# A change to a kernel

A Trainium2 kernel in raw Bass. Each change is traced through the code before it is run; then its result is given, and at the end why.

## The inputs

From the reference program:

~~~python
kernel_name = 'mk_perceiver_d2_seqx_r4_b8f390'
~~~

The reference program's inputs, by name, type and shape:

~~~text
x: float32 [16, 64, 256]
ctx_1024: float32 [16, 1601, 256]
mask_BxS_ik1: int32 [16, 64]
L0_xattn_Wq: float32 [256, 256]
L0_xattn_bq: float32 [256]
L0_xattn_Wk: float32 [256, 256]
L0_xattn_bk: float32 [256]
L0_xattn_Wv: float32 [256, 256]
L0_xattn_bv: float32 [256]
L0_xattn_Wfc: float32 [256, 256]
L0_xattn_bfc: float32 [256]
L0_attn_W_DQ: float32 [128, 16]
L0_attn_W_UQ: float32 [16, 128]
L0_attn_W_DKV: float32 [256, 16]
L0_attn_W_UKV: float32 [32, 256]
L0_attn_W_QR: float32 [64, 16]
L0_attn_W_KR: float32 [64, 16]
L0_attn_W_O: float32 [16, 16]
L0_attn_q_norm_w: float32 [16]
L0_attn_k_norm_w: float32 [16]
L0_ffn_tile_sigs: float32 [8, 32]
L0_ffn_W: float32 [8, 256, 256]
L0_ffn_b: float32 [8, 256]
L1_xattn_Wq: float32 [256, 256]
L1_xattn_bq: float32 [256]
L1_xattn_Wk: float32 [256, 256]
L1_xattn_bk: float32 [256]
L1_xattn_Wv: float32 [256, 256]
L1_xattn_bv: float32 [256]
L1_attn_W_in: float32 [2056, 256]
L1_attn_conv_w: float32 [512, 1, 4]
L1_attn_conv_b: float32 [512]
L1_attn_A_log: float32 [8, 64]
L1_attn_D: float32 [8]
L1_attn_dt_bias: float32 [8]
L1_attn_W_out: float32 [256, 512]
L1_ffn_gate_w: float32 [64, 256]
L1_ffn_gate_bias: float32 [64]
L1_ffn_We_gate: float32 [64, 256, 128]
L1_ffn_We_up: float32 [64, 256, 128]
L1_ffn_We_down: float32 [64, 128, 256]
L1_ffn_Ws_gate: float32 [256, 128]
L1_ffn_Ws_up: float32 [256, 128]
L1_ffn_Ws_down: float32 [128, 256]
~~~

## The kernel

This version passes the check below. Parts that the changes do not touch are left out, as marked.

~~~python
import math
from contextlib import ExitStack
import numpy as np
import concourse.bass as bass
from concourse import mybir
F32 = mybir.dt.float32
I32 = mybir.dt.int32
BF16 = mybir.dt.bfloat16
ALU = mybir.AluOpType
ACT = mybir.ActivationFunctionType
AX = mybir.AxisListType.X
ds = bass.ds
P = 128
B, S, D = 16, 64, 256
T = B * S
NT = T // P
DH = D // P
NK = 1601
KC = NK // P
# ... lines 20 to 27 left out
E, FE = 64, 128
# ... lines 29 to 32 left out
def bc(ap, axis, n):
    shape = list(ap.shape)
    shape.insert(axis, n)
    return ap.unsqueeze(axis).broadcast_to(shape)
def wait(eng, sem, value):
    if isinstance(value, int) and value <= 0:
        return
    eng.wait_ge(sem, value)
def perceiver(nc, a, out):
    with ExitStack() as ctx:
        def sb(name, shape, dt=F32, own=ctx, side="left"):
            return own.enter_context(nc.sbuf_tensor(name, shape, dt, side=side))
        def sem(name, own=ctx):
            return own.enter_context(nc.semaphore(name))
        ps = ctx.enter_context(nc.psum_tensor("ps", [P, 8, 512], F32))
        xt = sb("xt", [P, NT, D])
        xn = sb("xn", [P, NT, D])
        xnT = sb("xnT", [P, DH, T])
        ident = sb("ident", [P, P])
# ... lines 52 to 58 left out
        y_rows = nc.dram_tensor("y_rows", (P * P + T * 8, D), F32).ap()
        s_x = sem("x_loaded")
# ... lines 61 to 65 left out
        s_tr = sem("ln_tile_transposed")
        s_cp = sem("ln_xnT_copied")
        ln_done, ln_groups = [0], [0]
        def plan_norm(*ends):
            r, g0 = ln_done[0], ln_groups[0]
            ln_done[0] += 1
            ln_groups[0] += len(ends)
            return r, g0, tuple(zip((0,) + ends[:-1], ends))
        def norm_stats(p):
            nc.vector.bn_stats(stats[:, ds(p, 1), :].rearrange("p o x -> p (o x)"), xt[:, ds(p, 1), :].rearrange("p o d -> p (o d)"))
        def norm_moments(dve, plan, g, counted=0):
            a_, b_ = plan[2][g]
            for j in range(max(a_, counted), b_):
                nc.vector.bn_stats(stats[:, j, :], xt[:, j, :])
            dve.drain()
            for j in range(a_, b_):
                nc.vector.bn_aggr(mv[:, j, :], stats[:, j, :])
            dve.drain()
            nc.vector.tensor_scalar_add(vare[:, a_:b_], mv[:, a_:b_, 1], 1e-5).then_inc(s_stat, 1)
        def norm_roots(pool, plan, g):
            a_, b_ = plan[2][g]
            pool.wait_ge(s_stat, plan[1] + g + 1)
            nc.gpsimd.tensor_tensor(rstd[:, a_:b_], vare[:, a_:b_], neghalf[:, 0:b_ - a_], ALU.pow).then_inc(s_rstd, 1)
        def norm_apply(dve, plan, g):
            dve.wait_ge(s_rstd, plan[1] + g + 1)
# ... lines 91 to 110 stand in the diff
            def put(self, name, shape, src, dt=F32):
                t = sb("w_" + name, shape, dt, own=self.own, side=self.side)
                self.loads.append((t[:], src, self.s))
                return t
            def plain(self, name, src, dt=F32):
                return self.put(name, list(a[src].shape), a[src], dt)
            def rows(self, name, src):
                n = a[src].shape[0] // P
                return self.put(name, [P, n, a[src].shape[1]], a[src].rearrange("(h p) e -> p h e", h=n))
            def on_all(self, name, src):
                return self.put(name, [P, a[src].shape[0]], a[src].partition_broadcast(P))
# ... lines 122 to 148 stand in the diff
                          a["ctx_T"][ds(q * 4, 4), :, :].rearrange("x p k -> p x k")).then_inc(s[u], 16)
        def load_rows(eng, q, u, ctxN, s):
            eng.dma_start(ctxN[:, u, :, 0:KC, :].rearrange("p b c d -> p b (c d)"),
                          a["ctx_1024"][ds(q * 2, 2), 0:KC * P, :].rearrange("b (p c) d -> p b (c d)", c=KC)
                          ).then_inc(s[u], 16)
            eng.dma_start(ctxN[0:KR, u, :, KC, :],
                          a["ctx_1024"][ds(q * 2, 2), KC * P:NK, :].rearrange("b p d -> p b d")).then_inc(s[u], 16)
# ... lines 156 to 167 stand in the diff
        s_ex = sem("x_exp_done")
        s_pt = sem("x_probs_transposed")
        s_pca = sem("x_probsT_copied_act")
        s_pcv = sem("x_probsT_copied_dve")
        s_pv = sem("x_pv_done")
# ... lines 173 to 187 stand in the diff
            r = x_done[0]
            p0 = r * NT
# ... lines 190 to 254 stand in the diff
            ssum = own("ssum", [P, 2])
            rsum = own("rsum", [P, 2])
            groups = [(0, 4), (4, 8), (8, 12), (12, 13)]
            with nc.Block(no_gpsimd_drain=True) as block:
                def pe_scores(pe, p, u, q):
                    wait(pe, s_qc, (p + p0) + 1)
                    pe.wait_ge(s_ctxT[u], q * 16 + rt + 16)
                    wait(pe, s_ex, (p + p0))
# ... lines 263 to 268 left out
                    mm.then_inc(s_sc, 1)
                def pe_transposes(pe, p, u):
                    pe.wait_ge(s_ex, (p + p0) + 1)
                    for g, (c0, c1) in enumerate(groups):
                        if g < 2:
                            wait(pe, s_pca if g == 0 else s_pcv, 2 * (p + p0))
                        else:
                            pe.wait_ge(s_pca if g == 2 else s_pcv, 2 * (p + p0) + 1)
                        for c in range(c0, c1):
                            k = P if c < KC else KR
                            src = prob[:, u, c:KC * P:KC] if c < KC else prob[:, u, KC * P:NK]
                            mm = pe.transpose(ps[0:k, 4 + g % 2, (c - c0) * P:(c - c0 + 1) * P], src, ident[:])
                        mm.then_inc(s_pt, 1)
                def pe_pv(pe, p, u, q):
                    pe.wait_ge(s_pca, 2 * (p + p0) + 2)
                    pe.wait_ge(s_pcv, 2 * (p + p0) + 2)
                    pe.wait_ge(s_ctx[u], q * 32 + rr + 32)
                    wait(pe, s_un, (p + p0))
                    if not (isinstance(p, int) and p < 2):
                        pe.wait_ge(s_res, p + p0 - 1)
# ... lines 289 to 291 left out
                            mm = pe.matmul(ps[64 * b:64 * b + 64, 6, 0:D], pT[0:k, u, c, 64 * b:64 * b + 64],
                                           ctxN[0:k, u, b, c, :], start=c == 0, stop=c == NC_ - 1)
                    mm.then_inc(s_pv, 1)
# ... lines 295 to 350 stand in the diff
                    step(2, 0, 1, 0)
                    with pe.Fori(1, NT // 2 - 1) as i:
# ... lines 353 to 359 stand in the diff
                    norm_turn(pe, following, 0, 2)
# ... lines 361 to 367 stand in the diff
                    if prep:
                        prep.values(pe)
                    norm_turn(pe, following, 4, 6)
                    if prep:
                        prep.scores(pe)
                    norm_turn(pe, following, 6, NT)
                def vec_max(dve, p, u):
                    dve.wait_ge(s_sc, (p + p0) + 1)
# ... lines 376 to 379 left out
                    nc.vector.tensor_tensor(nb[:, u:u + 1], rowc[:, ds(p, 1)], en[:, u:u + 1], ALU.subtract).then_inc(s_mx, 1)
                def copy_group(eng, op, p, u, g, s):
                    c0, c1 = groups[g]
                    eng.wait_ge(s_pt, 4 * (p + p0) + g + 1)
                    if not (isinstance(p, int) and p < 2):
                        wait(eng, s_pv, (p + p0) - 1)
# ... lines 386 to 388 left out
                def vec_norm(dve, p, u):
                    dve.wait_ge(s_pv, (p + p0) + 1)
                    if not (isinstance(p, int) and p < 2):
                        wait(dve, s_ut, (p + p0) - 1)
# ... lines 393 to 395 left out
                def vec_residual(dve, p):
                    dve.wait_ge(s_omm, p + p0 + 1)
# ... lines 398 to 403 stand in the diff
                        nc.vector.memset(neghalf[:], -0.5)
# ... lines 405 to 437 stand in the diff
                        step(i * 2 + 2, 0)
                    if prep:
                        prep.constants(dve)
# ... lines 441 to 452 left out
                def act_exp(act, p, u):
                    act.wait_ge(s_mx, (p + p0) + 1)
                    if not (isinstance(p, int) and p < 2):
                        wait(act, s_pt, 4 * (p + p0) - 4)
                        wait(act, s_un, (p + p0) - 1)
                    nc.scalar.activation(prob[:, u, :], ps[:, 0:4, :].rearrange("p a n -> p (a n)")[:, 0:NK], ACT.Exp,
                                         bias=nb[:, u:u + 1], scale=1.0 / 16, accum_out=ssum[:, u:u + 1]).then_inc(s_ex, 1)
# ... lines 460 to 500 stand in the diff
                    norm_copies(act, following, 6, NT)
                @block.gpsimd
# ... lines 503 to 521 stand in the diff
                    norm_roots(pool, following, 1)
                @block.sync
                def _(sp):
                    def step(p, u, last=False):
                        if not last:
                            sp.wait_ge(s_sc, (p + p0) + 1)
                            load_columns(sp, p + 2, u, ctxT, s_ctxT)
                        if not (isinstance(p, int) and p < 1):
                            sp.wait_ge(s_pv, (p + p0))
# ... lines 531 to 540 left out
        def weights_latent(st):
            W = Weights(st, sem("latent_weights_loaded"))
# ... lines 543 to 553 left out
        def latent_preparation(w, st, sem):
# ... lines 555 to 663 left out
        def latent_and_ffn(w, prep, x1, sem):
# ... lines 665 to 675 left out
            def latent_attention():
                st = ExitStack()
                own = lambda name, shape, dt=F32: sb("la_" + name, shape, dt, own=st)
                HT = T // 2
# ... lines 680 to 850 left out
                with nc.Block(no_gpsimd_drain=True) as block:
# ... lines 852 to 861 left out
                    def _(pe):
                        def scores(j):
# ... lines 864 to 873 left out
                            mm.then_inc(s_sc, 1)
# ... lines 875 to 902 left out
                    def _(dve):
                        def soft(j):
                            u = j % 2
                            dve.wait_ge(s_sc, j + 1)
# ... lines 907 to 912 left out
                        def norm(j):
# ... lines 914 to 919 left out
                            nc.vector.tensor_tensor(av[:, u, :, :], o[:, :, 0:HD0], bc(rden[:, u, :], 2, HD0), ALU.mult).then_inc(s_nm, 1)
# ... lines 921 to 936 left out
                    def _(act):
                        for j in range(NT):
# ... lines 939 to 944 left out
                            for g in range(2):
                                act.wait_ge(s_pt, 2 * j + g + 1)
                                nc.scalar.copy(pT[:, u, 4 * g:4 * g + 4, :],
# ... lines 948 to 954 stand in the diff
                yo = sb("ffn_rows", [P, 4, 2, D], F32, own=st)
                yt = xn
                s_wd = sem("ffn_weights_placed_dve")
                s_wa = sem("ffn_weights_placed_act")
                s_wp = sem("ffn_weights_placed_pool")
                s_mm = sem("ffn_product")
                s_bias = sem("ffn_bias_added")
                s_yo = [sem("ffn_rows_copied_act"), sem("ffn_rows_copied_dve")]
# ... lines 963 to 968 left out
                with nc.Block(no_gpsimd_drain=True) as block:
                    def digits_of(eng, u):
                        return eng.value_load(choice[0:1, u // 2:u // 2 + 1], min_val=0, max_val=8 ** 8 - 1)
                    def place(eng, op, u, digits, which, s):
                        wait(eng, s_mm, u - RING + 1)
                        for g in which:
                            t = (digits >> (3 * (4 * (u % 2) + g))) & 7
                            op(wp[:, u % RING, g, :, :], wf[:, ds(t * DH, DH), :]).then_inc(s, 1)
# ... lines 977 to 991 left out
                    def _(pool):
                        pool.wait_ge(s_fw, n_fw)
                        for u in range(0, 16, 2):
# ... lines 995 to 997 left out
                            nc.gpsimd.tensor_tensor(xt[:, u // 2, :], xt[:, u // 2, :], fbias[:], ALU.add).then_inc(s_bias, 1)
                    @block.tensor
                    def _(pe):
                        pe.matmul(ps[:, 7, 0:D], sel[:].rearrange("t b s -> t (b s)"), fb[:], start=True, stop=True).then_inc(s_fb, 1)
                        for u in range(16):
                            pe.wait_ge(s_wd, 2 * u + 2)
                            pe.wait_ge(s_wa, sum(len(by_act(x)) for x in range(u + 1)))
                            pe.wait_ge(s_wp, sum(len(by_pool(x)) for x in range(u + 1)))
                            for h in range(DH):
                                for g in range(4):
                                    s0 = (4 * u + g) % (S // 2)
# ... lines 1009 to 1014 stand in the diff
                            act.wait_ge(s_yo[0], 2 * q + 2)
                            act.wait_ge(s_yo[1], 2 * q + 2)
# ... lines 1017 to 1021 left out
                        for u in range(16):
# ... lines 1023 to 1025 left out
                            if u in (4, 8):
                                take(act, nc.scalar.copy, u // 2 - 2, s_yo[0])
                            if u == 10:
                                move(0)
# ... lines 1030 to 1035 stand in the diff
                        dve.wait_ge(s_fb, 1)
                        nc.vector.tensor_copy(fbias[:], ps[:, 7, 0:D]).then_inc(s_fbc, 1)
                        for u in range(16):
                            if u % 2 == 0:
                                digits = digits_of(dve, u)
                            place(dve, nc.vector.tensor_copy, u, digits, (0, 2), s_wd)
                            if u in (6, 10):
# ... lines 1043 to 1058 stand in the diff
                     cw=W.plain("cw", "L1_attn_conv"), cb=W.plain("cb", "L1_attn_conv_b"), al=W.plain("al", "L1_attn_A_log"),
                     dcol=W.put("dcol", [P, CI], a["L1_attn_D2"][0].partition_broadcast(P)),
                     dcol2=W.put("dcol2", [P, CI], a["L1_attn_D2"][1].partition_broadcast(P)),
                     dtb=W.on_all("dtb", "L1_attn_dt_bias"), c_sel=W.plain("c_sel", "c_segments"), c_lvl=W.plain("c_lvl", "c_levels"))
            w["loaded"], w["loads"] = W.s, 16 * len(W.loads)
            return w, W.loads
        def state_space(w, w_moe, sync_first):
            st = ExitStack()
# ... lines 1067 to 1069 left out
            s_w, n_w = w["loaded"], w["loads"]
# ... lines 1071 to 1082 left out
            PC = 4 * S
# ... lines 1084 to 1109 left out
            s_sc = sem("ss_segments_copied")
# ... lines 1111 to 1525 left out
        def experts(w):
# ... lines 1527 to 1564 left out
            tiles = own("tiles", [P, E])
# ... lines 1566 to 1875 left out
            with nc.Block(no_gpsimd_drain=True) as block:
# ... lines 1877 to 2026 left out
                def _(sp):
# ... lines 2028 to 2037 left out
                    first = whole_fours(sp)
                    second = halves_fours(sp)
# ... lines 2040 to 2056 left out
            with nc.Block(no_gpsimd_drain=True) as block:
                @block.sync
                def _(sp):
# ... lines 2060 to 2062 left out
                    for j in range(NT):
                        src = y_rows[P * P + j * 8 * P:P * P + (j + 1) * 8 * P, :].rearrange("(p k) d -> p (k d)", k=8)
                        if j < NT - 1:
                            sp.dma_start(yg[:, j, :], src).then_inc(s_yg[j], 16)
                        else:
                            sp.dma_start(yg[:, j, 0:4 * D], src[:, 0:4 * D]).then_inc(s_yg[j], 16)
                            sp.dma_start(yg[:, j, 4 * D:8 * D], src[:, 4 * D:8 * D]).then_inc(s_yl2, 16)
# ... lines 2070 to 2081 left out
                def _(act):
                    for j in range(1, NT, 2):
                        for k in range(8):
                            ins = nc.scalar.activation(diag[:, j // 2, k, :], ident[:], ACT.Copy, scale=w8[:, j, k:k + 1])
                        ins.then_inc(s_dg, 1)
                    for j in range(NT):
                        act.wait_ge(s_ya, j + 1)
                        act.dma_start(out.rearrange("(j b) s d -> j (b s) d", b=2)[j], xt[:, j, :]).then_inc(s_out, 16)
                    act.wait_ge(s_out, 16 * NT)
                @block.vector
                def _(dve):
                    for j in range(NT):
                        if j % 2 == 0:
                            dve.wait_ge(s_yg[j], 16)
                            y = yg[:, j, :].rearrange("p (k d) -> p k d", k=8)
                            for k in range(8):
                                ins = nc.vector.scalar_tensor_tensor(xt[:, j, :], y[:, k, :], w8[:, j, k:k + 1], xt[:, j, :], ALU.mult, ALU.add)
                                dve.drain()
                        else:
                            dve.wait_ge(s_ws, j // 2 + 1)
                            ins = nc.vector.tensor_tensor(xt[:, j, :], xt[:, j, :], ps[:, j // 2, 0:D], ALU.add)
                        ins.then_inc(s_ya, 1)
            st.close()
        lat = ExitStack()
        w_la, loads_la = weights_latent(lat)
        used, signals = [], ExitStack()
        def passing(name):
            used.append(signals.enter_context(nc.semaphore(name)))
            return used[-1]
# ... lines 2111 to 2121 stand in the diff
            load_columns(sp, 1, 1, bufs0[1], s_ctxT)
            load_rows(sp, 1, 1, bufs0[0], s_ctx)
        cross_attention("x0", w_x0, True, bufs0, x0_first, lambda sp: issue(sp, loads_la), prep)
        x0.close()
        x1 = ExitStack()
        def x1_memory():
            bufs1 = context_buffers("x1", x1)
            w_x1, loads_x1 = weights_x1(x1)
            def first(sp):
                issue(sp, loads_x1)
                load_columns(sp, 0, 0, bufs1[1], s_ctxT)
                load_rows(sp, 0, 0, bufs1[0], s_ctx)
            def second(sp):
# ... lines 2135 to 2141 stand in the diff
        def x1_second(sp):
# ... lines 2143 to 2149 stand in the diff
        w_moe, loads_moe = weights_moe(moe)
        state_space(w_mix, w_moe, lambda sp: issue(sp, loads_moe))
        mix.close()
        experts(w_moe)
        moe.close()
def _constants():
# ... lines 2156 to 2168 left out
    for l in range(LV):
        w = 32 >> l
        mid = tc // (2 * w) * 2 * w + w - 1
        right = tc > mid
# ... lines 2173 to 2243 left out
~~~

## The check

Each version is built for the chip and then run in the instruction-level simulator with its race detector on. The run must end, and the outputs must be finite and agree with the reference within bounds. A version can fail by a data race, a semaphore race, a deadlock, NaN or inf, wrong values, a read of memory that it has not written, or a refusal by the build. The simulator fills memory that was never written with NaN and refuses most reads of bytes that still belong to an earlier tile.

## Change 1, to the kernel above

~~~diff
--- before.py
+++ after.py
@@ -91,20 +91,22 @@
             for j in range(*plan[2][g]):
                 nc.vector.tensor_scalar(xn[:, j, :], xt[:, j, :], mv[:, j, 0:1], rstd[:, j:j + 1],
                                         ALU.subtract, ALU.mult).then_inc(s_xn, 1)
-        def norm_turn(pe, plan, j0, j1):
+        def norm_turn(pe, plan, j0, j1, place=None):
             r = plan[0]
             for j in range(j0, j1):
                 pe.wait_ge(s_xn, r * NT + j + 1)
-                wait(pe, s_cp, r * NT + j - 3 if j > 3 else 0)
+                wait(pe, s_cp, r * NT + j - 3 if j > 3 and not place else 0)
+                bank, col = place(j) if place else (j % 4, 0)
                 for h in range(DH):
-                    mm = pe.transpose(ps[:, j % 4, h * P:(h + 1) * P], xn[:, j, h * P:(h + 1) * P], ident[:])
+                    mm = pe.transpose(ps[:, bank, col + h * P:col + (h + 1) * P], xn[:, j, h * P:(h + 1) * P], ident[:])
                 mm.then_inc(s_tr, 1)
-        def norm_copies(act, plan, j0, j1):
+        def norm_copies(act, plan, j0, j1, place=None):
             r = plan[0]
             for j in range(j0, j1):
-                act.wait_ge(s_tr, r * NT + j + 1)
+                act.wait_ge(s_tr, r * NT + (j | 1 if place else j) + 1)
+                bank, col = place(j) if place else (j % 4, 0)
                 nc.scalar.copy(xnT[:, :, j * P:(j + 1) * P],
-                               ps[:, j % 4, 0:D].rearrange("p (h t) -> p h t", h=DH)).then_inc(s_cp, 1)
+                               ps[:, bank, col:col + D].rearrange("p (h t) -> p h t", h=DH)).then_inc(s_cp, 1)
         class Weights:
             def __init__(self, own, s, side="left"):
                 self.own, self.s, self.loads, self.side = own, s, [], side
@@ -122,27 +124,76 @@
         def issue(eng, loads):
             for dst, src, s in loads:
                 eng.dma_start(dst, src).then_inc(s, 16)
+        def joined_weights(l, w, r, banks, st, side):
+            wq, wk, bq, bk = (w[k] for k in ("wq", "wk", "bq", "bk"))
+            b_turn, b_joined, b_small = banks
+            class joined:
+                turned = sb(l + "turned", [P, DH, D], own=st, side=side)
+                small = sb(l + "joined_biases", [P, D + 3], own=st, side=side)
+                def pe_turn(pe, src, bank):
+                    for h in range(DH):
+                        for g in range(DH):
+                            mm = pe.transpose(ps[:, bank, g * D + h * P:g * D + (h + 1) * P], src[:, h, g * P:(g + 1) * P], ident[:])
+                    mm.then_inc(s_wt, 1)
+                def pe_join(pe, right, bank):
+                    for h in range(DH):
+                        for g in range(DH):
+                            mm = pe.matmul(ps[:, bank, h * D:(h + 1) * D], joined.turned[:, g, h * P:(h + 1) * P], right[:, g, :],
+                                           start=g == 0, stop=g == DH - 1)
+                    mm.then_inc(s_wp, 1)
+                def pe_queries(pe):
+                    pe.wait_ge(w["loaded"], w["loads"])
+                    joined.pe_turn(pe, wq, b_turn)
+                    for e in range(DH):
+                        for g in range(DH):
+                            pe.matmul(ps[:, b_small, D + 1 + e:D + 2 + e], wk[:, g, e * P:(e + 1) * P], bq[:, g:g + 1],
+                                      start=g == 0, stop=g == DH - 1)
+                    pe.wait_ge(s_wf, 2 * r + 1)
+                    joined.pe_join(pe, wk, b_joined)
+                def pe_constants(pe):
+                    pe.wait_ge(s_wc, 3 * r + 1)
+                    for g in range(DH):
+                        pe.matmul(ps[:, b_small, 0:D], bk[:, g:g + 1].broadcast_to([P, P]), joined.turned[:, g, :],
+                                  start=g == 0, stop=g == DH - 1)
+                    for g in range(DH):
+                        mm = pe.matmul(ps[:, b_small, D:D + 1], bq[:, g:g + 1].broadcast_to([P, P]), bk[:, g:g + 1],
+                                       start=g == 0, stop=g == DH - 1)
+                    mm.then_inc(s_wp, 1)
+                def act_queries(act):
+                    act.wait_ge(s_wt, 2 * r + 1)
+                    nc.scalar.copy(joined.turned[:].rearrange("p h d -> p (h d)"), ps[:, b_turn, :]).then_inc(s_wf, 1)
+                    act.wait_ge(s_wp, 4 * r + 1)
+                    nc.scalar.copy(joined.small[:, D + 1:D + 3], ps[:, b_small, D + 1:D + 3])
+                    nc.scalar.copy(wq[:].rearrange("p h d -> p (h d)"), ps[:, b_joined, :]).then_inc(s_wc, 1)
+                def act_constants(act):
+                    act.wait_ge(s_wp, 4 * r + 2)
+                    nc.scalar.copy(joined.small[:, 0:D + 1], ps[:, b_small, 0:D + 1]).then_inc(s_wc, 1)
+            return joined
         def weights_x0(st):
             W = Weights(st, sem("x0_query_weights_loaded"))
             W2 = Weights(st, sem("x0_weights_loaded"))
-            w = dict(wq=W.rows("x0_wqT", "L0_xattn_WqT"), bq=W.plain("x0_bq", "L0_xattn_bq"),
-                     wk=W.rows("x0_wk", "L0_xattn_Wk"), bk=W.plain("x0_bk", "L0_xattn_bk"),
-                     maski=W.put("maski", [P, T], a["mask_BxS_ik1"].rearrange("b s -> (b s)").partition_broadcast(P), I32),
-                     maskci=W.plain("maskci", "mask_col", I32),
+            W1 = Weights(st, sem("x0_masks_loaded"))
+            w = dict(wq=W.rows("x0_wqT", "L0_xattn_WqT"), wk=W.rows("x0_wk", "L0_xattn_Wk"),
+                     bq=W.plain("x0_bq", "L0_xattn_bq"), bk=W.plain("x0_bk", "L0_xattn_bk"),
+                     maskci=W1.plain("maskci", "mask_col", I32),
+                     maski=W1.put("maski", [P, T], a["mask_BxS_ik1"].rearrange("b s -> (b s)").partition_broadcast(P), I32),
                      wv=W2.rows("x0_wvT", "L0_xattn_WvT"), wfc=W2.rows("x0_wfcT", "L0_xattn_WfcT"),
                      bv=W2.plain("x0_bv", "L0_xattn_bv"), bout=W2.on_all("x0_bfc", "L0_xattn_bfc"))
             w["maskf"] = w["maski"][:].bitcast(F32)
             w["maskcf"] = w["maskci"][:].bitcast(F32)
             w["negc"] = sb("negc", [P, NT], own=st)
             w["loaded"], w["loads"] = W.s, 16 * len(W.loads)
+            w["loaded1"], w["loads1"] = W1.s, 16 * len(W1.loads)
             w["loaded2"], w["loads2"] = W2.s, 16 * len(W2.loads)
-            return w, W.loads, W2.loads
+            w["joined"] = joined_weights("x0", w, 0, (4, 5, 6), st, "left")
+            return w, W.loads, W1.loads, W2.loads
         def weights_x1(st):
             W = Weights(st, sem("x1_weights_loaded"), "right")
             w = dict(wq=W.rows("x1_wq", "L1_xattn_Wq"), wk=W.rows("x1_wkT", "L1_xattn_WkT"), wv=W.rows("x1_wv", "L1_xattn_Wv"),
                      bq=W.plain("x1_bq", "L1_xattn_bq"), bk=W.plain("x1_bk", "L1_xattn_bk"), bv=None,
                      bout=W.on_all("x1_bv", "L1_xattn_bv"))
             w["loaded"], w["loads"] = w["loaded2"], w["loads2"] = W.s, 16 * len(W.loads)
+            w["joined"] = joined_weights("x1", w, 1, (0, 1, 2), st, "right")
             return w, W.loads
         def load_columns(eng, q, u, ctxT, s):
             eng.dma_start(ctxT[:, u, :, :, :].rearrange("p b h k -> p (b h) k"),
@@ -156,12 +207,13 @@
         s_ctx = [sem(f"ctx_rows_loaded{u}") for u in range(2)]
         s_ctxT = [sem(f"ctx_cols_loaded{u}") for u in range(2)]
         x_done = [0]
-        s_qmm = sem("x_q_product")
-        s_q = sem("x_q_ready")
+        s_wt = sem("x_weight_turned")
+        s_wf = sem("x_weight_copied")
+        s_wp = sem("x_weight_product")
+        s_wc = sem("x_joined_weight_ready")
+        s_bo = sem("x0_out_bias_ready")
         s_q2mm = sem("x_qk_product")
-        s_qb = sem("x_q_dot_bk")
         s_q2 = sem("x_qk_ready")
-        s_rc = sem("x_constants_ready")
         s_qc = sem("x_qcur_ready")
         s_sc = sem("x_scores_done")
         s_mx = sem("x_max_taken")
@@ -173,15 +225,13 @@
         s_un = sem("x_u_normalised")
         s_ut = sem("x_u_transposed")
         s_uc = sem("x_uT_copied")
-        s_vmm = sem("x_v_product")
-        s_v = sem("x_v_ready")
         s_omm = sem("x_out_product")
         s_res = sem("x_residual_added")
         s_bias = sem("x_out_bias_added")
         def context_buffers(l, own):
             return (sb(l + "ctxN", [P, 2, 2, NC_, D], own=own, side="right"),
                     sb(l + "ctxT", [P, 2, 2, DH, NK], own=own, side="right"))
-        def cross_attention(l, weights, masked, bufs, sync_first, sync_second, prep=None):
+        def cross_attention(l, weights, masked, bufs, sync_first, sync_second, prep=None, arrive=None):
             st = ExitStack()
             rt = x_done[0] * 16 * (NT // 2)
             rr = x_done[0] * 32 * (NT // 2)
@@ -190,65 +240,47 @@
             x_done[0] += 1
             ctxN, ctxT = bufs
             w = weights
-            plan, following = plan_norm(4, 8), plan_norm(6, 8)
+            plan, following = plan_norm(2, NT), plan_norm(6, NT)
             lr = plan[0]
             own = lambda name, shape, dt=F32: sb(l + name, shape, dt, own=st)
             wq, wk, wv, bq, bk, bv = (w[k] for k in ("wq", "wk", "wv", "bq", "bk", "bv"))
             s_w = w["loaded"]
-            QT = xn[:].rearrange("p j d -> p (j d)").rearrange("p (h t) -> p h t", h=DH)
-            Q2T = xnT
+            joined = w["joined"]
+            turned, small = joined.turned, joined.small
+            Q2 = own("Q2", [P, NT, DH, P])
             rowc = own("rowc", [P, NT])
-            def pe_queries(pe, n, banks):
+            def late_place(j):
+                return (4, 6, 7)[j // 2 - 1], j % 2 * D
+            first, second, third = (0, 2), (2, 4), (4, 8)
+            def pe_queries(pe, tiles, place, apart=True):
+                t0, t1 = tiles
                 for e in range(DH):
+                    bank, col = place[e]
                     for h in range(DH):
-                        mm = pe.matmul(ps[:, banks[e], :], wq[:, h, e * P:(e + 1) * P], xnT[:, h, n * 512:(n + 1) * 512],
+                        mm = pe.matmul(ps[:, bank, col:col + (t1 - t0) * P], wq[:, h, e * P:(e + 1) * P], xnT[:, h, t0 * P:t1 * P],
                                        start=h == 0, stop=h == DH - 1)
-                    mm.then_inc(s_qmm, 1)
-            def pe_carried(pe, n, banks):
-                pe.wait_ge(s_q, 4 * r + 2 * n + 2)
+                    if apart or e == DH - 1:
+                        mm.then_inc(s_q2mm, 1)
+            def vec_queries(dve, tiles, place, counts):
+                t0, t1 = tiles
                 for e in range(DH):
-                    for h in range(DH):
-                        mm = pe.matmul(ps[:, banks[e], :], wk[:, h, e * P:(e + 1) * P], QT[:, h, n * 512:(n + 1) * 512],
-                                       start=h == 0, stop=h == DH - 1)
-                    mm.then_inc(s_q2mm, 1)
-            def pe_constants(pe, n, bank):
-                for j in range(4):
-                    for h in range(DH):
-                        mm = pe.matmul(ps[:, bank, j:j + 1], QT[:, h, (4 * n + j) * P:(4 * n + j + 1) * P], bk[:, h:h + 1],
-                                       start=h == 0, stop=h == DH - 1)
-                mm.then_inc(s_qb, 1)
-            def act_queries(act, n, banks):
-                for e in range(DH):
-                    act.wait_ge(s_qmm, 4 * r + 2 * n + e + 1)
-                    nc.scalar.activation(QT[:, e, n * 512:(n + 1) * 512], ps[:, banks[e], :], ACT.Identity,
-                                         bias=bq[:, e:e + 1]).then_inc(s_q, 1)
-            def vec_carried(dve, n, banks):
-                for e in range(DH):
-                    dve.wait_ge(s_q2mm, 4 * r + 2 * n + e + 1)
-                    dst = Q2T[:, e, n * 512:(n + 1) * 512]
+                    bank, col = place[e]
+                    dve.wait_ge(s_q2mm, 5 * r + counts[e])
+                    dst = Q2[:, t0:t1, e, :]
+                    src = ps[:, bank, col:col + (t1 - t0) * P].rearrange("p (j t) -> p j t", j=t1 - t0)
                     if masked:
-                        ins = nc.vector.tensor_tensor(dst, ps[:, banks[e], :], w["maskf"][:, n * 512:(n + 1) * 512], ALU.mult)
+                        ins = nc.vector.scalar_tensor_tensor(dst, src, small[:, D + 1 + e:D + 2 + e],
+                                                             w["maskf"][:, t0 * P:t1 * P].rearrange("p (j t) -> p j t", j=t1 - t0),
+                                                             ALU.add, ALU.mult)
                     else:
-                        ins = nc.vector.tensor_copy(dst, ps[:, banks[e], :])
+                        ins = nc.vector.tensor_scalar(dst, src, small[:, D + 1 + e:D + 2 + e], None, ALU.add)
                     ins.then_inc(s_q2, 1)
-            def vec_constants(dve, n, bank):
-                dve.wait_ge(s_qb, 2 * r + n + 1)
-                tiles = slice(4 * n, 4 * n + 4)
-                if masked:
-                    nc.vector.scalar_tensor_tensor(rowc[:, tiles], ps[:, bank, 0:4], 1.0 / 16, w["maskcf"][:, tiles],
-                                                   ALU.mult, ALU.mult).then_inc(s_rc, 1)
-                    dve.drain()
-                    nc.vector.tensor_tensor(rowc[:, tiles], rowc[:, tiles], w["negc"][:, tiles], ALU.add)
-                    dve.drain()
-                else:
-                    nc.vector.tensor_scalar(rowc[:, tiles], ps[:, bank, 0:4], 1.0 / 16, None, ALU.mult).then_inc(s_rc, 1)
-                    dve.drain()
+            place_first, place_second, place_third = ((4, 0), (5, 0)), ((5, 0), (5, D)), ((4, 0), (5, 0))
             qcur = own("qcur", [P, 2, DH, P])
             prob = own("prob", [P, 2, NK])
             pT = own("pT", [P, 2, NC_, P])
             un = own("un", [P, 2, D])
             UT = own("UT", [P, 2, DH, P])
-            vT = own("vT", [P, 2, DH, P])
             mx = own("mx", [P, 2])
             en = own("en", [P, 2])
             nb = own("nb", [P, 2])
@@ -295,56 +327,61 @@
                 def pe_ut(pe, p, u):
                     pe.wait_ge(s_un, (p + p0) + 1)
                     wait(pe, s_uc, (p + p0))
-                    if masked:
-                        wait(pe, s_v, p)
                     for h in range(DH):
                         mm = pe.transpose(ps[:, 7, h * P:(h + 1) * P], un[:, u, h * P:(h + 1) * P], ident[:])
                     mm.then_inc(s_ut, 1)
-                def pe_v(pe, p, u):
-                    if masked:
-                        if isinstance(p, int) and p == 0:
-                            pe.wait_ge(w["loaded2"], w["loads2"])
-                        pe.wait_ge(s_uc, p + 1)
-                        for e in range(DH):
-                            for h in range(DH):
-                                mm = pe.matmul(ps[:, 7, D + e * P:D + (e + 1) * P], wv[:, h, e * P:(e + 1) * P], UT[:, u, h, :],
-                                               start=h == 0, stop=h == DH - 1)
-                        mm.then_inc(s_vmm, 1)
                 def pe_out(pe, p, u):
-                    if masked:
-                        pe.wait_ge(s_v, p + 1)
-                    else:
-                        pe.wait_ge(s_uc, p + p0 + 1)
-                    src, ww = (vT, w["wfc"]) if masked else (UT, wv)
+                    pe.wait_ge(s_uc, p + p0 + 1)
                     for h in range(DH):
-                        mm = pe.matmul(ps[:, 6, D:2 * D], src[:, u, h, :], ww[:, h, :], start=h == 0, stop=h == DH - 1)
+                        mm = pe.matmul(ps[:, 6, D:2 * D], UT[:, u, h, :], wv[:, h, :], start=h == 0, stop=h == DH - 1)
                     mm.then_inc(s_omm, 1)
+                def pe_join_values(pe):
+                    pe.wait_ge(s_wf, 2)
+                    for g in range(DH):
+                        mm = pe.matmul(ps[:, 6, 0:D], bv[:, g:g + 1].broadcast_to([P, P]), w["wfc"][:, g, :], start=g == 0, stop=g == DH - 1)
+                    mm.then_inc(s_wp, 1)
+                    pe.wait_ge(s_uc, 1)
+                    joined.pe_join(pe, w["wfc"], 7)
+                    pe.wait_ge(s_bo, 1)
                 @block.tensor
                 def _(pe):
                     if r == 0:
                         pe.wait_ge(s_const, 16)
-                    norm_turn(pe, plan, 0, NT)
-                    pe.wait_ge(s_w, w["loads"])
-                    pe.wait_ge(s_cp, lr * NT + NT)
-                    pe_queries(pe, 0, (0, 1))
-                    pe_carried(pe, 0, (4, 5))
-                    pe_constants(pe, 0, 2)
-                    pe.wait_ge(s_rc, 2 * r + 1)
+                    if masked:
+                        joined.pe_queries(pe)
+                    norm_turn(pe, plan, 0, 2)
+                    pe.wait_ge(s_wc, 3 * r + 1)
+                    pe.wait_ge(s_cp, lr * NT + 2)
+                    pe_queries(pe, first, place_first)
+                    if masked:
+                        joined.pe_constants(pe)
                     pe_scores(pe, 0, 0, 0)
-                    pe_queries(pe, 1, (6, 7))
+                    norm_turn(pe, plan, 2, 4, late_place)
+                    pe.wait_ge(s_wc, 3 * r + 2)
+                    norm_turn(pe, plan, 4, NT, late_place)
+                    pe.wait_ge(s_cp, lr * NT + 4)
+                    pe_queries(pe, second, place_second, False)
+                    pe.wait_ge(s_q2, 6 * r + 4)
                     pe_transposes(pe, 0, 0)
-                    pe_carried(pe, 1, (6, 7))
-                    pe.wait_ge(s_q2, 4 * r + 4)
-                    pe_constants(pe, 1, 7)
                     def step(p, u, q, qb):
                         pe_scores(pe, p, u, q)
-                        if not (isinstance(p, int) and p < 2):
-                            pe_v(pe, p - 2, u)
+                        if isinstance(p, int) and p == 1:
+                            pe.wait_ge(s_pca, 2 * p0 + 2)
+                            pe.wait_ge(s_pcv, 2 * p0 + 2)
+                            pe.wait_ge(s_cp, lr * NT + NT)
+                            pe_queries(pe, third, place_third)
+                        if masked and isinstance(p, int) and p == 2:
+                            pe_join_values(pe)
                         pe_pv(pe, p - 1, 1 - u, qb)
+                        if isinstance(p, int) and p == 1:
+                            pe.wait_ge(s_q2, 6 * r + 6)
                         pe_transposes(pe, p, u)
-                        if isinstance(p, int) and p == 1:
-                            pe.wait_ge(s_rc, 2 * r + 2)
+                        if masked and isinstance(p, int) and p == 2:
+                            pe.wait_ge(s_wc, 3)
                         pe_ut(pe, p - 1, 1 - u)
+                        if masked and isinstance(p, int) and p == 1:
+                            pe.wait_ge(w["loaded2"], w["loads2"])
+                            joined.pe_turn(pe, wv, 6)
                         if not (isinstance(p, int) and p < 2):
                             pe_out(pe, p - 2, u)
                     step(1, 1, 0, 0)
@@ -353,7 +390,6 @@
                         step(i * 2 + 1, 1, i, i)
                         step(i * 2 + 2, 0, i + 1, i)
                     step(NT - 1, 1, NT // 2 - 1, NT // 2 - 1)
-                    pe_v(pe, NT - 2, 0)
                     pe_pv(pe, NT - 1, 1, NT // 2 - 1)
                     if prep:
                         prep.composites(pe)
@@ -361,7 +397,6 @@
                     pe_ut(pe, NT - 1, 1)
                     pe_out(pe, NT - 2, 0)
                     norm_turn(pe, following, 2, 3)
-                    pe_v(pe, NT - 1, 1)
                     norm_turn(pe, following, 3, 4)
                     pe.wait_ge(s_res, p0 + NT - 1)
                     pe_out(pe, NT - 1, 1)
@@ -398,6 +433,20 @@
                     nc.vector.tensor_tensor(xt[:, ds(p, 1), :], xt[:, ds(p, 1), :], ps[:, 6:7, D:2 * D], ALU.add).then_inc(s_res, 1)
                     dve.drain()
                     norm_stats(p)
+                def vec_constants(dve, t0, t1):
+                    scratch = prob[:, 1, 0:(t1 - t0) * D].rearrange("p (j d) -> p j d", d=D)
+                    dve.wait_ge(s_wc, 3 * r + 2)
+                    nc.vector.tensor_tensor(scratch, xn[:, t0:t1, :], bc(small[:, 0:D], 1, t1 - t0), ALU.mult)
+                    dve.drain()
+                    nc.vector.tensor_reduce(rowc[:, t0:t1], scratch, AX, ALU.add)
+                    dve.drain()
+                    nc.vector.tensor_scalar(rowc[:, t0:t1], rowc[:, t0:t1], small[:, D:D + 1], 1.0 / 16, ALU.add, ALU.mult)
+                    dve.drain()
+                    if masked:
+                        nc.vector.tensor_tensor(rowc[:, t0:t1], rowc[:, t0:t1], w["maskcf"][:, t0:t1], ALU.mult)
+                        dve.drain()
+                        nc.vector.tensor_tensor(rowc[:, t0:t1], rowc[:, t0:t1], w["negc"][:, t0:t1], ALU.add)
+                        dve.drain()
                 @block.vector
                 def _(dve):
                     if r == 0:
@@ -405,33 +454,47 @@
                         dve.drain()
                     if r == 0:
                         dve.wait_ge(s_x, 16)
+                    def come(j0, j1):
+                        if arrive:
+                            arrive(dve, j0, j1)
+                    come(0, 2)
                     norm_moments(dve, plan, 0)
-                    norm_moments(dve, plan, 1)
+                    come(2, 5)
                     norm_apply(dve, plan, 0)
-                    norm_apply(dve, plan, 1)
-                    dve.wait_ge(s_w, w["loads"])
+                    come(5, NT)
                     if masked:
+                        dve.wait_ge(w["loaded1"], w["loads1"])
                         nc.vector.tensor_copy(w["maskf"], w["maski"][:])
                         nc.vector.tensor_copy(w["maskcf"], w["maskci"][:])
                         dve.drain()
                         nc.vector.tensor_scalar(w["negc"][:], w["maskcf"], -NEG, NEG, ALU.mult, ALU.add)
-                        dve.drain()
-                    vec_carried(dve, 0, (4, 5))
-                    vec_constants(dve, 0, 2)
+                    for j in range(2, 5):
+                        norm_stats(j)
+                    dve.wait_ge(s_wc, 3 * r + 1)
+                    vec_queries(dve, first, place_first, (1, 2))
+                    norm_moments(dve, plan, 1, 5)
+                    vec_constants(dve, *first)
+                    norm_apply(dve, plan, 1)
                     vec_max(dve, 0, 0)
+                    vec_queries(dve, second, place_second, (3, 3))
                     copy_group(dve, nc.vector.tensor_copy, 0, 0, 1, s_pcv)
                     copy_group(dve, nc.vector.tensor_copy, 0, 0, 3, s_pcv)
-                    vec_carried(dve, 1, (6, 7))
-                    vec_constants(dve, 1, 7)
+                    vec_constants(dve, 2, NT)
                     def step(p, u):
+                        if masked and isinstance(p, int) and p == 2:
+                            dve.wait_ge(s_wp, 3)
+                            nc.vector.tensor_tensor(w["bout"][:], w["bout"][:], ps[:, 6, 0:D], ALU.add).then_inc(s_bo, 1)
                         vec_max(dve, p, u)
+                        if isinstance(p, int) and p == 1:
+                            vec_queries(dve, third, place_third, (4, 5))
                         vec_norm(dve, p - 1, 1 - u)
                         copy_group(dve, nc.vector.tensor_copy, p, u, 1, s_pcv)
                         copy_group(dve, nc.vector.tensor_copy, p, u, 3, s_pcv)
+                        if isinstance(p, int) and p == 2:
+                            dve.wait_ge(s_bias, NT * r + NT)
                         if not (isinstance(p, int) and p < 2):
                             vec_residual(dve, p - 2)
                     step(1, 1)
-                    dve.wait_ge(s_bias, NT * r + NT)
                     step(2, 0)
                     with dve.Fori(1, NT // 2 - 1) as i:
                         step(i * 2 + 1, 1)
@@ -460,41 +523,36 @@
                 def act_ut(act, p, u):
                     act.wait_ge(s_ut, p + p0 + 1)
                     nc.scalar.copy(UT[:, u, :, :], ps[:, 7, 0:D].rearrange("p (h t) -> p h t", h=DH)).then_inc(s_uc, 1)
-                def act_v(act, p, u):
-                    if masked:
-                        if isinstance(p, int) and p == 0:
-                            act.wait_ge(w["loaded2"], w["loads2"])
-                        act.wait_ge(s_vmm, p + 1)
-                        for e in range(DH):
-                            ins = nc.scalar.activation(vT[:, u, e, :], ps[:, 7, D + e * P:D + (e + 1) * P], ACT.Identity,
-                                                       bias=bv[:, e:e + 1])
-                        ins.then_inc(s_v, 1)
                 @block.scalar
                 def _(act):
-                    norm_copies(act, plan, 0, NT)
-                    act.wait_ge(s_w, w["loads"])
-                    act_queries(act, 0, (0, 1))
+                    if masked:
+                        joined.act_queries(act)
+                    norm_copies(act, plan, 0, 2)
+                    if masked:
+                        joined.act_constants(act)
+                    norm_copies(act, plan, 2, 4, late_place)
                     act_exp(act, 0, 0)
-                    act_queries(act, 1, (6, 7))
                     copy_group(act, nc.scalar.copy, 0, 0, 0, s_pca)
                     copy_group(act, nc.scalar.copy, 0, 0, 2, s_pca)
+                    norm_copies(act, plan, 4, NT, late_place)
                     def step(p, u):
                         act_exp(act, p, u)
-                        if not (isinstance(p, int) and p < 2):
-                            act_v(act, p - 2, u)
+                        if masked and isinstance(p, int) and p == 2:
+                            act.wait_ge(s_wp, 4)
+                            nc.scalar.copy(wv[:].rearrange("p h d -> p (h d)"), ps[:, 7, :]).then_inc(s_wc, 1)
                         copy_group(act, nc.scalar.copy, p, u, 0, s_pca)
                         copy_group(act, nc.scalar.copy, p, u, 2, s_pca)
                         act_ut(act, p - 1, 1 - u)
                     step(1, 1)
+                    if masked:
+                        act.wait_ge(s_wt, 2)
+                        nc.scalar.copy(turned[:].rearrange("p h d -> p (h d)"), ps[:, 6, :]).then_inc(s_wf, 1)
                     step(2, 0)
                     with act.Fori(1, NT // 2 - 1) as i:
                         step(i * 2 + 1, 1)
                         step(i * 2 + 2, 0)
                     step(NT - 1, 1)
-                    act_v(act, NT - 2, 0)
                     act_ut(act, NT - 1, 1)
-                    act_v(act, NT - 1, 1)
-                    act.wait_ge(s_qc, p0 + NT)
                     norm_copies(act, following, 0, 6)
                     if prep:
                         prep.keep_scores(act)
@@ -503,19 +561,24 @@
                 def _(pool):
                     def load_q(p, u):
                         if not (isinstance(p, int) and p < 2):
-                            wait(pool, s_sc, (p + p0) - 1)
-                        nc.gpsimd.tensor_copy(qcur[:, u, :, :], Q2T[:, :, ds(p * P, P)]).then_inc(s_qc, 1)
+                            pool.wait_ge(s_sc, (p + p0) - 1)
+                        nc.gpsimd.tensor_copy(qcur[:, u, :, :], Q2[:, ds(p, 1), :, :].rearrange("p o h t -> p (o h) t")).then_inc(s_qc, 1)
                     norm_roots(pool, plan, 0)
-                    norm_roots(pool, plan, 1)
-                    pool.wait_ge(s_q2, 4 * r + 2)
+                    pool.wait_ge(s_q2, 6 * r + 2)
                     load_q(0, 0)
                     load_q(1, 1)
+                    norm_roots(pool, plan, 1)
+                    pool.wait_ge(s_q2, 6 * r + 4)
+                    load_q(2, 0)
+                    load_q(3, 1)
                     pool.wait_ge(w["loaded2"], w["loads2"])
+                    if masked:
+                        pool.wait_ge(s_bo, 1)
                     pool.wait_ge(s_xn, lr * NT + NT)
                     for j in range(NT):
                         nc.gpsimd.tensor_tensor(xt[:, j, :], xt[:, j, :], w["bout"][:], ALU.add).then_inc(s_bias, 1)
-                    pool.wait_ge(s_q2, 4 * r + 4)
-                    with pool.Fori(1, NT // 2) as i:
+                    pool.wait_ge(s_q2, 6 * r + 6)
+                    with pool.Fori(2, NT // 2) as i:
                         load_q(i * 2, 0)
                         load_q(i * 2 + 1, 1)
                     norm_roots(pool, following, 0)
@@ -948,7 +1011,7 @@
                                                ps[:, 4 + g, :].rearrange("p (i t) -> p i t", i=4)).then_inc(s_pc, 1)
                         norm_copies(act, following, 0, NT)
                 st.close()
-            def routed_ffn(first, second):
+            def routed_ffn(first, second, joined):
                 st = ExitStack()
                 RING = 3
                 wp = sb("ffn_position_weights", [P, RING, 4, DH, D], F32, own=st)
@@ -1009,6 +1072,10 @@
                                     mm = pe.matmul(ps[32 * g:32 * g + 32, u // 2, (u % 2) * D:(u % 2 + 1) * D], xnT[:, h, s0:T:S // 2],
                                                    wp[:, u % RING, g, h, :], start=h == 0, stop=h == DH - 1)
                             mm.then_inc(s_mm, 1)
+                        pe.wait_ge(s_yo[0], 2)
+                        pe.wait_ge(s_yo[1], 1)
+                        joined.pe_queries(pe)
+                        joined.pe_constants(pe)
                     @block.scalar
                     def _(act):
                         def move(q):
@@ -1030,6 +1097,8 @@
                         take(act, nc.scalar.copy, 4, s_yo[0])
                         take(act, nc.scalar.copy, 6, s_yo[0])
                         move(1)
+                        joined.act_queries(act)
+                        joined.act_constants(act)
                     @block.vector
                     def _(dve):
                         dve.wait_ge(s_fw, n_fw)
@@ -1043,16 +1112,20 @@
                                 take(dve, nc.vector.tensor_copy, u // 2 - 2, s_yo[1])
                         take(dve, nc.vector.tensor_copy, 5, s_yo[1])
                         take(dve, nc.vector.tensor_copy, 7, s_yo[1])
+                st.close()
+                def arrive(dve, j0, j1):
+                    if j0 == 0:
                         dve.wait_ge(s_yt, 4 * 16)
-                        for j in range(NT):
-                            dve.wait_ge(s_bias, j + 1)
-                            nc.vector.tensor_tensor(xt[:, j, :], xt[:, j, :], yt[:, j, :], ALU.add)
-                st.close()
+                        dve.wait_ge(s_bias, NT)
+                    for j in range(j0, j1):
+                        nc.vector.tensor_tensor(xt[:, j, :], xt[:, j, :], yt[:, j, :], ALU.add)
+                    dve.drain()
+                return arrive
             latent_attention()
             ctx_x1, w_x1, first, second = x1()
-            routed_ffn(first, second)
+            arrive = routed_ffn(first, second, w_x1["joined"])
             st.close()
-            return ctx_x1, w_x1
+            return ctx_x1, w_x1, arrive
         def weights_mixer(st):
             W = Weights(st, sem("mixer_weights_loaded"))
             w = dict(win=W.rows("win", "L1_attn_W_inT"), wdt=W.rows("wdt", "L1_attn_W_dtT"), wout=W.rows("wout", "L1_attn_W_outT"),
@@ -2111,11 +2184,12 @@
         prep = latent_preparation(w_la, lat, passing)
         x0 = ExitStack()
         bufs0 = context_buffers("x0", x0)
-        w_x0, loads_x0, loads_x0_out = weights_x0(x0)
+        w_x0, loads_x0, loads_x0_masks, loads_x0_out = weights_x0(x0)
         def x0_first(sp):
-            sp.dma_start(xt[:], a["x"].rearrange("(j b) s d -> (b s) j d", b=2)).then_inc(s_x, 16)
             sp.dma_start(ident[:], a["c_ident"]).then_inc(s_const, 16)
             issue(sp, loads_x0)
+            sp.dma_start(xt[:], a["x"].rearrange("(j b) s d -> (b s) j d", b=2)).then_inc(s_x, 16)
+            issue(sp, loads_x0_masks)
             load_columns(sp, 0, 0, bufs0[1], s_ctxT)
             load_rows(sp, 0, 0, bufs0[0], s_ctx)
             issue(sp, loads_x0_out)
@@ -2135,7 +2209,7 @@
                 load_columns(sp, 1, 1, bufs1[1], s_ctxT)
                 load_rows(sp, 1, 1, bufs1[0], s_ctx)
             return bufs1, w_x1, first, second
-        bufs1, w_x1 = latent_and_ffn(w_la, prep, x1_memory, passing)
+        bufs1, w_x1, arrive = latent_and_ffn(w_la, prep, x1_memory, passing)
         lat.close()
         mix = ExitStack()
         w_mix, loads_mix = weights_mixer(mix)
@@ -2143,7 +2217,7 @@
             issue(sp, loads_mix)
             for s in used:
                 sp.sem_clear(s)
-        cross_attention("x1", w_x1, False, bufs1, lambda sp: None, x1_second)
+        cross_attention("x1", w_x1, False, bufs1, lambda sp: None, x1_second, arrive=arrive)
         x1.close()
         signals.close()
         moe = ExitStack()
~~~

### Trace

1. Hunks in order.
- `norm_turn` and `norm_copies` gain `place`, giving a bank and a column.
- `joined_weights` is new: `turned`, `small`, and folding wq·wk through banks (4,5,6) for x0 and (0,1,2) for x1.
- The x0 loads are split over W, W1 and W2. Besides W1's, the new semaphores are s_wt, s_wf, s_wp, s_wc, s_bo.
- In cross attention, `Q2` replaces `Q2T = xnT` and `QT` in xn; queries come in three lots; vT and s_v go; wv is folded with wfc at step 2.
- The DVE, ACT and Pool orders change.
- `routed_ffn` runs x1's fold on PE and ACT, and its final residual add moves into `arrive`, after `st.close()`.
- x0 DMAs are reordered; `arrive` is passed to x1.

2. Is the fold algebra right? `pe_turn` writes the block `src[:, h, g*P:...]` transposed at `g*D + h*P`, so `turned[:, g, :]` is e by input. `pe_join` contracts e with `wk[:, g, :]`, giving [input, d], copied into wq. The bias column is `wk` against `bq`. The row constant is xn·(Wq bk)+bq·bk, then 1/16, then the mask, as before. For x0, turned(wv) against wfc gives the joint weight, and bv·wfc is added to `bout`. All match the removed code.

3. Semaphore totals. x0: s_wt 2, s_wf 2, s_wp 4 (fold, constants, bias, value fold), s_wc 3. x1 then waits 2r+1=3, 3, 4r+1=5, 4r+2=6, 3r+1=4, 3r+2=5. s_q2mm gets 2+1+2=5 per layer, with waits 1,2 / 3,3 / 4,5. s_q2 gets 6. They agree. `s_wp` in `routed_ffn` is a local, but `joined_weights` closes over the outer one.

4. x0 start, banks. The turn fills bank 4; ACT copies it (s_wf 1); the fold fills 5; ACT copies small from 6, then 5 (s_wc 1). PE waits s_wc 1 and s_cp 2 before `pe_queries(first)` in 4 and 5, and `pe_constants` waits s_wc 1 before bank 6. Does `start=True` in bank 6 spoil earlier columns? The Trainium skill's PSUM page says it clears bits, not data, over the bank; each small group is complete before the next starts. No partial sum is open.

5. Late tiles: j=2,3 in bank 4, 4,5 in 6, 6,7 in 7, with no s_cp wait. Can bank 4 still be read by DVE? `pe_scores(0)` waits s_qc 1, Pool waits s_q2 2, so both first reads are over. Bank 6 waits `s_wc, 3 * r + 2`. ACT waits `(j | 1)+1`, so it never reads a bank while PE writes the other half. `second` goes to bank 5; PE waits s_q2 4 before transposes into 4 and 5, and s_cp 4 covers bank 4.

6. Does this start deadlock? DVE: first queries, moments 1, constants (s_wc 2), apply 1, max 0, second queries. Pool: load_q 0 and 1, then roots 1, none depending on later DVE work. ACT: copies 2–3, exp 0 (s_mx 1, before second queries), groups 0 and 2, copies 4–7. PE needs s_cp 8 only in step 1. No cycle.

7. Step 1: PE waits s_pca and s_pcv 2p0+2 and s_cp 8 before `third` in 4 and 5, then s_q2 6 before `pe_transposes(1)`. DVE does third right after max 1. `pe_pv(0)` writes bank 6 after s_cp 8. `pe_turn(wv, 6)` follows `pe_ut(0)`, which waited s_un 1, so DVE's bank 6 read has ended; loaded2 is waited first. ACT overwrites `turned` after s_wt 2, having passed s_wp 2 earlier.

8. Step 2: `pe_join_values` waits s_wf 2, writes bank 6 (s_wp 3), waits s_uc 1, writes bank 7 (s_wp 4), waits s_bo 1. DVE adds bank 6 to bout before max 2; ACT after exp 2 copies bank 7 into wv (s_wc 3), which PE awaits before `pe_ut(1)`. Pool waits s_bo before its eight adds; it already issued load_q 2 and 3, so scores 2 and 3 are not blocked. DVE waits s_bias just before residual 0. A middle trip, load_q(4), waits s_sc p0+3, reached by then. No cycle.

9. Removed waits. ACT's `s_qc` wait guarded xnT as the query buffer; Q2 is separate now, and PE's last xnT read precedes the following transposes on PE, which complete in order. UT slot reuse: `pe_ut(p)` follows `pe_out(p-2)` on PE, and ACT waits s_ut. Bank 6: `pe_pv(p)` waits s_res p+p0-1, and `pe_out(p-2)` follows `pe_ut(p-1)`'s s_un. The dropped `pe_v(NT-2)` also waited s_uc before `prep.composites`; whether that hidden code writes bank 7 is not shown.

10. DVE scratch and drains. `prob[:, 1, 0:1536]` fits in 1601 and is used before exp 1, which needs max 1. xn[2:8] was applied before second queries waited s_q2mm 3, which PE raises after s_xn 8. negc lost its drain, but `norm_moments` and `vec_constants` drain before its read. maskf is drained before `vec_queries`.

11. `routed_ffn`: PE's fold uses banks 0, 1, 2 after s_yo[0]≥2 (banks 0 and 2) and s_yo[1]≥1 (bank 1), provided `take` counts one each, as the act waits `2 * q + 2` suggest. ACT issues move(1) first; that depends on DVE takes, not on the new PE work.

12. After `st.close()`, can anything write over `yo` while its DMA still reads? x1's DVE waits `s_yt, 4 * 16` before its first write; ACT, PE and Pool follow through s_stat, s_xn, s_q2. SP's step waits s_sc first. yt is xn: `norm_apply(plan, 0)` writes tiles 0–1 only after `come(0, 2)` with its drain; `come(5, NT)` reads tiles not yet overwritten. arrive's semaphores come from `passing`, held until `signals.close()`.

13. x1_second clears `used`, which now includes semaphores that `arrive` waits on. If it runs after any SP step, s_sc implies scores, queries and DVE tiles 0–1, so the s_yt and s_bias waits are past. Its call site is left out.

14. Space: Q2 adds 8 KiB and turned with small about 3 KiB, vT returns 2 KiB. The total needs hidden weight sizes. Broadcast stationary operands have step 0; the Trainium skill names only a column range that contains 0.

15. Every printed order closes. The riskiest access is the freed FFN buffer with the moved waits, closed by `dve.wait_ge(s_yt, 4 * 16)` at j0 == 0. Left over are the unseen place of `sync_second`, the prep banks and space. The forecast is a pass.

Verdict before the run: it passes the check (chance of passing: 72 in 100).

### Result

The version passed the check. It also gave the right result on a Trainium2 chip.

## Why change 1 passed

A near version failed with a data race:

~~~text
PsumBankConflict: PSUM bank conflict (core 0): Activation READ(ps) and the earlier PE WRITE(ps) both use PSUM bank 2, partitions 0-31, and nothing orders them: the earlier instruction is PE instruction #1131 and engine Activation is only synchronized with PE instructions through #1127.
Prior Instruction I-2614 :  PE Matmult out=[dt.float32@ps_set+1280:[[4096, 128], [1, 1]]] in=[dt.float32@w_x1_bk_set+1:[[2, 128], [1, 1]], dt.float32@w_x1_bq_set+1:[[2, 128], [0, 128]]] start_tensor_calc=False stop_tensor_calc=True tile_size=(128, 128) tile_position=(0, 0)  update:S[x_weight_product]++1
[cut]
~~~

From that version to this one:

~~~diff
--- before.py
+++ after.py
@@ -152,4 +152,5 @@
                     joined.pe_join(pe, wk, b_joined)
                 def pe_constants(pe):
+                    pe.wait_ge(s_wc, 3 * r + 1)
                     for g in range(DH):
                         pe.matmul(ps[:, b_small, 0:D], bk[:, g:g + 1].broadcast_to([P, P]), joined.turned[:, g, :],
~~~

The easiest break is x1's fold in `routed_ffn`, where PE issues `joined.pe_queries(pe)` and `joined.pe_constants(pe)` back to back. With `(0, 1, 2)`, `b_small` is bank 2. ACT reads that bank in `nc.scalar.copy(joined.small[:, D + 1:D + 3], ps[:, b_small, D + 1:D + 3])`, while the constants write its columns 0 to D. The columns are disjoint, but the Trainium skill's PSUM page makes any two engines on one bank and quadrant at once a collision.

`pe.wait_ge(s_wc, 3 * r + 1)` keeps them apart. Its value is 4 for x1, and ACT raises s_wc with the wq copy, queued behind that read.

The near version lacks only this line. Its message names PE #1131 writing `ps_set+1280`, which is 2*512 + 256, column D of bank 2, from `w_x1_bk` and `w_x1_bq`. ACT is ordered only through #1127. Four matmuls, 1128 to 1131, make up `pe_constants`, so #1127 is the end of `pe_join`, matching `act.wait_ge(s_wp, 4 * r + 1)`. The ACT access is likely the small copy: the message gives its bank but not its instruction, and `act_constants` waits for the later count.

In x0 the same value is already awaited before `pe_queries(pe, first, place_first)`, so there the line adds nothing.

The trace in hindsight. The forecast was right. Step 4 named the deciding wait, but only for x0's bank 6, where an earlier wait on s_wc already orders the pair. Step 11 took x1's banks 0, 1 and 2 and checked only the earlier `take` reads; it missed ACT's small copy from bank 2 against the constants, the place that really needed the wait.

The counts recompute: s_wc waits 4 and 5 for x1, five s_q2mm, 8 KiB for Q2.

Steps 9, 13 and 14 left the prep banks, the call site of `x1_second` and the space total to unprinted lines, and step 11 assumed that `take` counts one each. The pass settles these for the checker, and the chip run gave the right result.

To carry over. When a helper that shares a PSUM bank and quadrant between two groups of matmuls is reused with its calls back to back, check at each call site that the other engine's read of the first group is awaited before the second group writes, even in other columns, or that this read itself waits for both groups.
